# A change to a kernel

A Trainium2 kernel in raw Bass. Each change is traced through the code before it is run; then its result is given, and at the end why.

## The inputs

From the reference program:

~~~python
kernel_name = 'mk_seq_postln_d1_jaxref_r8_8f351b'
~~~

The reference program's inputs, by name, type and shape:

~~~text
L0_attn_x: float32 [8, 512, 128]
L0_attn_Wq: float32 [128, 1024]
L0_attn_Wk: float32 [128, 1024]
L0_attn_Wv: float32 [128, 1024]
L0_attn_Wo: float32 [1024, 128]
L0_attn_null_k: float32 [1, 16, 1, 64]
L0_attn_null_v: float32 [1, 16, 1, 64]
L0_attn_logit_scale: float32 [16]
L0_ffn_wg: float32 [32, 128]
L0_ffn_w1: float32 [32, 128, 128]
L0_ffn_w2: float32 [32, 128, 128]
L0_ffn_w3: float32 [32, 128, 128]
L0_ffn_sw1: float32 [128, 128]
L0_ffn_sw2: float32 [128, 128]
L0_ffn_sw3: float32 [128, 128]
~~~

## The kernel

This version passes the check below. Parts that the changes do not touch are left out, as marked.

~~~python
from contextlib import ExitStack
import concourse.bass as bass
from concourse import mybir
F32 = mybir.dt.float32
F16 = mybir.dt.float16
BF16 = mybir.dt.bfloat16
I32 = mybir.dt.int32
U32 = mybir.dt.uint32
ALU = mybir.AluOpType
ACT = mybir.ActivationFunctionType
AX = mybir.AxisListType.X
NB, T, C, H, D = 8, 512, 128, 16, 64
E, TOPK, NG = 32, 4, 8
N = NB * T
CAP = int(1.25 * N * TOPK / E)
NT = N // 128
ROW = 130
# ... lines 18 to 26 left out
PBUF = 3
# ... lines 28 to 32 left out
KQ_AT = (-11, -10, -10, -9)
V_AT = (0, -1)
X_AT = (-24, -18, -4)
# ... lines 36 to 51 stand in the diff
    return NE - NA + x_ if x_ < NA else x_ - NA
# ... lines 53 to 59 stand in the diff
          ("place",), ("place",), ("project v",), ("max", 1, 1), ("copy v",), ("place",)),
         (("pair", 0), ("project qk",), ("max", 0, 0), ("high qk",), ("pair", 2), ("max", 1, 0), ("copy qk",),
          ("place",), ("place",), ("place",), ("max", 0, 2), ("project v",), ("copy v",), ("place",)))
ORDER = (("max", 1, 2), ("take y",), ("place",), ("slow",), ("take y",), ("copy v",), ("project qk",), ("high p",),
         ("scores", 2), ("scores", 1), ("take y",), ("place",), ("place",), ("copy qk",), ("pair", 1), ("max", 0, 1),
# ... lines 65 to 81 left out
class Count:
    def __init__(self, sem):
        self.sem, self.n = sem, 0
    def up(self, by=1):
        self.n += by
        return (self.sem, self.n)
# ... lines 88 to 90 left out
    def wait_ge(self, sem, value):
        if sem is not None and self.met.get(sem.num, 0) < value:
            self.met[sem.num] = value
            self.e.wait_ge(sem, value)
def bank_for(half=None):
    return 7 if half is None else 6 + half
def columns(name, q, half=None):
# ... lines 98 to 102 left out
def span(half=None):
    return (0, 4) if half is None else (2 * half, 2 * half + 2)
def last_of(half):
    return half[0] if half else 1
def plan(count):
# ... lines 108 to 114 left out
    def step(*what):
        steps.append(what)
    def mark(name, *key, by, n=1):
        marks[(name, *key)] = c[by].up(n)
    taken, clock, free_at, free = False, 0, 0, ()
    def pause(n):
        until = clock + n
        while clock < until:
            yield
# ... lines 124 to 228 left out
    def max_pair(n, part, base):
        mx_base[n, part] = base
        store = {0: st_free, 2: mx_free, 5: pj_free}[base]
        step("max pair", n, part, base, store[0] + store[1])
        mark("mx_pe", n, part, by="c_mx")
        store[0] = store[1] = None
# ... lines 235 to 325 left out
    def finish(b, *half):
        whole = not half
        if whole:
            while ("xa", 4 * b + 3) not in marks:
# ... lines 330 to 336 stand in the diff
            if whole:
                yield from take()
            else:
                yield
        def unlock(*keys):
            if whole:
                release(*keys)
# ... lines 344 to 357 stand in the diff
                mark(f"{name} {h}", b, by="c_dv")
        part("stats", 0)
        yield
# ... lines 361 to 373 left out
        yield from wait(0)
        dv("normalize", by="c_na")
        yield from wait(1)
# ... lines 377 to 379 left out
        yield from wait(2)
# ... lines 381 to 383 left out
        yield from wait(3)
# ... lines 385 to 387 left out
        yield from wait(4)
        dv("logit max", by="c_dm")
        dv("logit shift", by="c_dm")
# ... lines 391 to 407 stand in the diff
        dv("weight sum")
        part("one hot", 0)
        yield
# ... lines 411 to 418 left out
        yield from wait(6)
# ... lines 420 to 422 left out
        yield from wait(7)
# ... lines 424 to 441 left out
        dv("payw")
        yield
        dv("kept")
# ... lines 445 to 456 stand in the diff
    def last_unit():
        b, u = NB - 1, 4 * NB - 1
        step("last turn", 0, pj_free[0])
# ... lines 460 to 469 left out
        for half in (0, 1):
# ... lines 471 to 474 left out
        for half in (0, 1):
# ... lines 476 to 479 left out
        for half in (0, 1):
            step("last out", half)
            mark("wo", u, half, by="c_pm")
        for half in (0, 1):
# ... lines 484 to 487 left out
    def scatter():
        if not left and ready:
            b = ready.pop(0)
            left.extend((b, q, k) for q in range(4) for k in range(4))
        if left:
            b, q, k = left.pop(0)
            step("scatter", b, q, k)
            mark("scat", b, q // 2, by=("c_sc0", "c_sc")[q // 2], n=16)
# ... lines 496 to 506 stand in the diff
        step("product", x_)
        step("outs", x_)
    def rows_out(x_):
        for k in range(5):
            step("rows out", x_, k)
# ... lines 512 to 517 left out
    def up(i):
        down()
        for name in ("dense up", "dense silu", "dense times"):
            step(name, i)
        begun.append(i)
    todo = {}
    def at(ms, fn, *args):
        todo.setdefault(ms, []).append((fn, args))
# ... lines 526 to 548 left out
    def place(*more):
# ... lines 550 to 600 left out
    for ms in range(-8, NH + 3):
# ... lines 602 to 610 left out
                fn(*args)
        qk, vv = pick(proj_qk), pick(proj_v)
# ... lines 613 to 623 stand in the diff
                place(slow)
            quick.append(row_max((ms + LM - 4) // 4))
            if ms < 0:
                while quick:
# ... lines 628 to 632 left out
        if 0 <= ms - 3 < NH:
            ys.append(take_y(ms - 3))
        for name, *args in EARLY[ms % 2] if ms < 0 else (ORDER, ORDER2, ORDER3, ORDER4)[ms % 4]:
            if name == "scores" and live:
                scores(ms, *args)
# ... lines 638 to 645 stand in the diff
            elif name == "pair" and mlive:
                part, *base = args
                max_pair((ms + LM) // 2 * 2, part, *(base or [0 if ms < 0 and len(mx_base) % 2 else 2]))
# ... lines 649 to 664 left out
            elif name in ("high qk", "copy qk"):
                for fn, args in qk:
                    {"high qk": proj_qk_high, "copy qk": proj_qk_copy}[name](*args)
            elif name == "scatter":
# ... lines 669 to 676 stand in the diff
        if ms - 3 >= 0 and (ms - 3) % 4 == 3:
            u = (ms - 3) // 4
# ... lines 679 to 681 left out
                    slow.append(finish(u // 4))
    while outq or slow:
# ... lines 684 to 781 stand in the diff
    down()
    return steps, marks, {name: x.sem for name, x in c.items()}
# ... lines 784 to 786 left out
def program(nc, ctx, x, Wq, Wk, Wv, Wo, null_k, null_v, logit_scale, wg, w1, w2, w3, sw1, sw2, sw3, out):
    def sb(name, shape, dt):
        return ctx.enter_context(nc.sbuf_tensor(name, shape, dt))
    def sem(name):
# ... lines 791 to 797 stand in the diff
    Q2 = sb("Q2", [128, 4, 2, 2, 512], F16)
    KH = sb("KH", [128, 2, 512], F16)
    KL = sb("KL", [128, 2, 512], F16)
    QH = sb("QH", [128, 2, 512], F16)
# ... lines 802 to 806 left out
    PH = sb("PH", [128, PBUF, 1280], F16)
    PL = sb("PL", [128, PBUF, 1280], F16)
# ... lines 809 to 825 left out
    X = sb("X", [128, 4, 128], F32)
    XR = sb("XR", [128, 4, 128], F32)
    XHL = sb("XHL", [128, 2, 1024], F16)
    X1 = sb("X1", [128, NT, 128], F32)
    X1T = sb("X1T", [128, 512], F32)
    PAY = sb("PAY", [128, 4, 4, ROW], F32)
# ... lines 832 to 851 left out
    RS = sb("RS", [128, 4], F32)
# ... lines 853 to 867 left out
    IFA = sb("IFA", [128, NT, 4], F32)
# ... lines 869 to 878 left out
    DF = sb("DF", [128, 4, 4], F32)
    DEST = sb("DEST", [128, 4, 4], I32)
# ... lines 881 to 887 stand in the diff
    XH, XL = XHL[:, :, 0:512], XHL[:, :, 512:1024]
    XS = BIG[:, 1024:1536].bitcast(F16)
# ... lines 890 to 894 left out
    steps, marks, s = plan(lambda name: Count(sem(name)))
    def at(*key):
        if key in marks:
            return marks[key]
        assert key[1] < 0, key
        return None, 0
    s_zero, s_const, s_k2z, s_k2 = sem("s_zero"), sem("s_const"), sem("s_k2z"), sem("s_k2")
    s_pay0, s_fill, s_dz0, s_ls, s_ls8, s_wqs = (sem(n) for n in ("s_pay0", "s_fill", "s_dz0", "s_ls", "s_ls8", "s_wqs"))
    s_wh, s_wl = sem("s_wh"), sem("s_wl")
    l_wk, l_wq, l_ls, l_nc, l_wv, l_wo, l_wg, l_sw = (
# ... lines 905 to 910 stand in the diff
    s_wsh, s_wsl, s_hid, s_sil, s_hs, s_o, s_oc = (
        sem(n) for n in ("s_wsh", "s_wsl", "s_hid", "s_sil", "s_hs", "s_o", "s_oc"))
    s_sh, s_sl = sem("s_sh"), sem("s_sl")
    l_set = [sem(f"l_set{j}") for j in range(NA + ND)]
    s_pair, s_add, s_ve, s_rs, s_nb, s_x2 = (sem(n) for n in ("s_pair", "s_add", "s_ve", "s_rs", "s_nb", "s_x2"))
    s_acc, s_xy = sem("s_acc"), sem("s_xy")
    s_kp, s_gw = sem("s_kp"), sem("s_gw")
    s_dup, s_dsil, s_dh, s_ddn, s_dacc = (sem(n) for n in ("s_dup", "s_dsil", "s_dh", "s_ddn", "s_dacc"))
    LAST = 4 * NB - 1
    x_b = x.rearrange("b (q p) c -> b p q c", p=128)
    def parts_of(name, b, half=None):
        if b < NB - 1:
            return ((name, b),)
        return tuple((name, b, h) for h in (0, 1) if half in (None, h))
# ... lines 925 to 948 left out
        return t[:, :, :, :, :].rearrange("p a b c d -> p (a b c d)").bitcast(F32)
    ph1, ph3, ph4, ph2 = flat(K1), flat(K2), flat(Q1), flat(Q2)
# ... lines 951 to 969 stand in the diff
        return t.rearrange("p (m n) -> p m n", m=3)
    def split_of(t):
        return t.bitcast(F16).rearrange("p (w n) -> p w n", w=2)
# ... lines 973 to 976 left out
    def unit_done(u):
        return tuple(("st", 4 * u + 3, seg) for seg in range(3))
# ... lines 979 to 990 left out
    def out_of(k):
        return PS[:, 3 + k // 4, 128 * (k % 4):128 * (k % 4) + 128]
    def gate_of(d, n0, n1):
        return GW[:, d, n0:n1] if d < ND else GA[:, d - ND, n0 - NT + 4:n1 - NT + 4]
# ... lines 995 to 1020 left out
    def tensor(e):
        w = Line(e)
        def bank_free(keys):
            for key in keys:
                w.wait_ge(*at(*key))
        def three(out, halves, m, x_of, free):
            high, low = halves[:, 0, 128 * m:128 * m + 128], halves[:, 1, 128 * m:128 * m + 128]
            for o, n in free:
                e.matmul(out(o, n), high, x_of(0, o, n), start=True, stop=False)
                e.matmul(out(o, n), high, x_of(1, o, n), start=False, stop=False)
            for o, n in free:
# ... lines 1032 to 1038 stand in the diff
                w.wait_ge(s_sl, SPLITS.index(x_) + 1)
            else:
                halves = EWS[(x_ - NA) % 4]
                w.wait_ge(s_wsh, x_ - NA + 1)
                w.wait_ge(s_wsl, x_ - NA + 1)
            w.wait_ge(s_sil, x_)
            w.wait_ge(s_hs, x_)
            if x_ == 0:
                for seg in range(3):
# ... lines 1048 to 1054 stand in the diff
            three(lambda o, n: PSF[:, 896 + o:896 + o + n], halves, 1, rows, ((128, 512),)).then_inc(s_hid, 1)
        def product(x_):
            if x_ < NA:
                w2_x = SETS[x_][0][:, 2, :]
                w.wait_ge(l_set[x_], 48)
            else:
                w2_x = EW[:, (x_ - NA) % 4, 2, :]
                w.wait_ge(l_w[(x_ - NA) % 4], 48 * ((x_ - NA) // 4 + 1))
            w.wait_ge(s_hs, x_ + 1)
            for tiles in (0, 1, 2, 3), (4,):
                w.wait_ge(s_oc, 5 * (x_ - 1) + tiles[-1] + 1)
                if x_ == 0 and tiles == (4,):
                    w.wait_ge(*at("y", NH - 1))
# ... lines 1068 to 1074 left out
        def dense_up(i):
            d, b = DENSE[i]
            w.wait_ge(s_sh, SPLITS.index(set_of(d)) + 1)
            w.wait_ge(s_sl, SPLITS.index(set_of(d)) + 1)
            w.wait_ge(l_xa[b], 16)
            w.wait_ge(s_dh, i)
            if i == 0:
                w.wait_ge(*at("xa", LAST, "first"))
# ... lines 1083 to 1099 left out
        for name, *a in steps:
# ... lines 1101 to 1179 left out
            elif name == "max pair":
# ... lines 1181 to 1190 left out
                for pp, q, c0 in tiles:
                    for ab in range(2):
                        rows = slice(64 * ab, 64 * ab + 64)
# ... lines 1194 to 1359 left out
        def begin(i):
            b, q0, q1 = parts[i]
            w.wait_ge(s_oc, 5 * NE)
            w.wait_ge(s_hs, NE)
            w.wait_ge(s_dacc, len(DENSE))
# ... lines 1365 to 1369 left out
        for i, (b, q0, q1) in enumerate(parts):
# ... lines 1371 to 1373 left out
            e.matmul(part, IDF[:, :], y_of(b)[:, q0:q1, 1, :], start=False, stop=True).then_inc(s_xy, 1)
            if i == 3:
                begin(8)
    def scalar(e):
        w = Line(e)
        def silu(x_):
            w.wait_ge(s_hid, 2 * x_ + 1)
            w.wait_ge(s_hs, x_ - 1)
            if x_ == 0:
                w.wait_ge(*at("yT", LAST - 1, 1))
            if x_ == 1:
# ... lines 1385 to 1391 stand in the diff
            if y_ == 2:
# ... lines 1393 to 1399 stand in the diff
            w.wait_ge(s_hid, 2 * (x_ - 3) if r >= 4 else 0)
            for key in projected:
                w.wait_ge(*at(*key))
            e.activation(EWS[r % 4][:, 0, :], EW[:, r % 4, 0:2, :].rearrange("p m n -> p (m n)"), ACT.Copy).then_inc(s_wsh, 1)
        def high_set(j):
            if j == SHARED:
                w.wait_ge(l_sw, 48)
                w.wait_ge(*at("ng", LAST))
            else:
                w.wait_ge(l_set[j], 48)
                for key in SETS[j][2]:
                    w.wait_ge(*at(*key))
            t, halves = (SW, SWS) if j == SHARED else SETS[j][0:2]
            e.activation(halves[:, 0, :], t[:, 0:2, :].rearrange("p m n -> p (m n)"), ACT.Copy).then_inc(s_sh, 1)
        def dense_silu(i):
            w.wait_ge(s_dup, 2 * i + 1)
            w.wait_ge(s_dh, i - 1)
            if i == 0:
                w.wait_ge(*at("lp", NH - 3))
            e.activation(DSIL[:, i % 2, :], PS[:, 5, :], ACT.Silu).then_inc(s_dsil, 1)
        for name, *a in steps:
            if name == "setup":
# ... lines 1422 to 1424 left out
                e.activation(WKH[:, :], wk_f, ACT.Copy).then_inc(s_wh, 1)
            elif name == "split q":
                w.wait_ge(s_wqs, 1)
                e.activation(WQH[:, :], wqs, ACT.Copy).then_inc(s_wh, 1)
# ... lines 1429 to 1516 left out
            elif name == "last r copy":
# ... lines 1518 to 1520 left out
                w.wait_ge(*at("wo", LAST - 4))
                e.activation(RT[0:16, t], PS[0:16, bank_for(half), 256:512], ACT.Copy).then_inc(s["c_am"], 1)
            elif name == "normalize":
# ... lines 1524 to 1531 left out
                for q in range(*span(*half)):
                    i = e.activation(X1[:, 4 * b + q, :], XA[:, b % 2, q, :], ACT.Identity, bias=SH1[:, q:q + 1],
                                     scale=RS[:, q:q + 1])
                i.then_inc(s["c_na"], 1)
            elif name == "x1 copy":
                b, *half = a
                q0, q1 = span(*half)
# ... lines 1539 to 1541 left out
                e.activation(X1T[:, t], PS[:, bank_for(*half), 256:512] if half else MISC, ACT.Copy).then_inc(s["c_am"], 1)
            elif name == "gate exp":
                b, *half = a
                q = slice(*span(*half))
                w.wait_ge(*at("logit shift", b, *half))
# ... lines 1547 to 1562 stand in the diff
                high_weights(*a)
            elif name == "silu":
                silu(*a)
# ... lines 1566 to 1569 left out
        for i, (b, q0, q1) in enumerate(parts):
# ... lines 1571 to 1578 left out
    def vector(e):
# ... lines 1580 to 1590 left out
        def low_weights(x_):
# ... lines 1592 to 1594 left out
            w.wait_ge(s_hid, 2 * (x_ - 3) if r >= 4 else 0)
            e.tensor_tensor(EWS[r % 4][:, 1, :], EW[:, r % 4, 0:2, :].rearrange("p m n -> p (m n)"), EWS[r % 4][:, 0, :],
                            ALU.subtract).then_inc(s_wsl, 1)
        def low_set(j):
            w.wait_ge(s_sh, SPLITS.index(j) + 1)
            w.wait_ge(*((l_sw, 48) if j == SHARED else (l_set[j], 48)))
            t, halves = (SW, SWS) if j == SHARED else SETS[j][0:2]
            e.tensor_tensor(halves[:, 1, :], t[:, 0:2, :].rearrange("p m n -> p (m n)"), halves[:, 0, :],
                            ALU.subtract).then_inc(s_sl, 1)
        def times(x_):
            w.wait_ge(s_hid, 2 * x_ + 2)
            w.wait_ge(s_sil, x_ + 1)
            w.wait_ge(s_o, rows_done(x_ - 2))
            if x_ == 0:
                for key in unit_done(LAST - 1):
                    w.wait_ge(*at(*key))
            e.tensor_tensor(HS[:, x_ % 2, :], PSF[:, 896:1536], SIL[:, x_ % 2, 0:640], ALU.mult).then_inc(s_hs, 1)
        def form_weights(k):
            d = WEIGHTS[k]
            for b in range(NB):
                for key in parts_of("kept", b) + parts_of("index float", b):
# ... lines 1616 to 1625 stand in the diff
            w.wait_ge(s_ddn, i - 1)
            if i == 0:
                for key in unit_done(LAST):
                    w.wait_ge(*at(*key))
            e.tensor_tensor(DH[:, i % 2, :], PS[:, 6, :], DSIL[:, i % 2, :], ALU.mult).then_inc(s_dh, 1)
        def before_in_batch(i):
            return max((k + 1 for k in range(i) if DENSE[k][1] == DENSE[i][1]), default=0)
        def dense_add(i):
# ... lines 1634 to 1641 stand in the diff
            if d == SHARED:
                x1b = X1[:, 4 * b:4 * b + 4, :].rearrange("p q c -> p (q c)")
                e.tensor_tensor(x1b, PS[:, 7, :], x1b, ALU.add).then_inc(s_dacc, 1)
                return
            w.wait_ge(s_gw, WEIGHTS.index(d) + 1)
# ... lines 1647 to 1651 left out
        for name, *a in steps:
            if name == "setup":
                e.memset(PAY[:, :, :, :], 0.0).then_inc(s_pay0, 1)
                w.wait_ge(s_pay0, 1)
                e.memset(pay_rows[:, :, 128:129].bitcast(I32), FAR).then_inc(s_fill, 1)
# ... lines 1657 to 1666 left out
                e.tensor_tensor(WKL[:, :], wk_f, WKH[:, :], ALU.subtract).then_inc(s_wl, 1)
# ... lines 1668 to 1831 left out
                e.tensor_scalar(VE[:, q], MV[:, q, 1], EPS, None, ALU.add).then_inc(s["c_dv"], 1)
            elif name == "logit max":
                b, *half = a
                q0, q1 = span(*half)
                w.wait_ge(*at("gate", b, *half))
                e.tensor_reduce(LMX[:, q0:q1], logits(*half), AX, ALU.max).then_inc(s["c_dm"], 1)
            elif name == "logit shift":
                b, *half = a
                q0, q1 = span(*half)
# ... lines 1841 to 1848 left out
                e.tensor_reduce(SM[:, q], powers(*half), AX, ALU.add).then_inc(s["c_dv"], 1)
# ... lines 1850 to 1853 left out
                e.tensor_reduce(GM[:, q, :].rearrange("p q g -> p (q g)"), g4(powers(*half)), AX, ALU.max).then_inc(s["c_dv"], 1)
# ... lines 1855 to 1860 left out
            elif name == "group drop":
                b, *half = a
                q0, q1 = span(*half)
# ... lines 1864 to 1866 left out
            elif name == "masked":
                b, *half = a
                q0, q1 = span(*half)
                drop = DROP[:, q0:q1, :].rearrange("p q g -> p (q g)").unsqueeze(2).broadcast_to((128, 8 * (q1 - q0), 4))
                w.wait_ge(*at("group drop", *a))
                e.tensor_tensor(g4(MS[:, q0:q1, :]), g4(powers(*half)), drop, ALU.subtract).then_inc(s["c_dv"], 1)
# ... lines 1873 to 1888 left out
                e.tensor_copy(chosen(b)[:, q, :], I8[:, q, 0:4]).then_inc(s["c_dv"], 1)
# ... lines 1890 to 1893 left out
                e.tensor_reduce(SW4[:, q], V8[:, q, 0:4], AX, ALU.add).then_inc(s["c_dv"], 1)
# ... lines 1895 to 1930 left out
            elif name in ("pick 0", "pick 1"):
# ... lines 1932 to 1934 left out
                for q in range(*span(h)):
                    if b == NB - 1:
                        place = PS[:, bank_for(h), columns("places", q, h)].unsqueeze(1).broadcast_to(wide)
# ... lines 1938 to 1948 left out
            elif name == "row":
# ... lines 1950 to 1954 left out
                e.tensor_scalar(OV[:, q, :], PK[:, q, :], float(CAP), float(FAR), ALU.is_ge,
                                ALU.mult).then_inc(s["c_dv"], 1)
            elif name == "dest":
# ... lines 1958 to 1960 left out
                for h in half or (0, 1):
                    w.wait_ge(*at("scat", b - 1, h))
                w.wait_ge(*at("filled", 0))
                e.tensor_tensor(DEST[:, q, :], DF[:, q, :], OV[:, q, :], ALU.add).then_inc(s["c_dv"], 1)
            elif name == "payw":
                b, *half = a
                q0, q1 = span(*half)
                w.wait_ge(*at("weight reciprocal", *a))
                for h in half or (0, 1):
                    w.wait_ge(*at("scat", b - 1, h))
                e.tensor_tensor(PAY[:, q0:q1, :, 129], V8[:, q0:q1, 0:4], RW[:, q0:q1].unsqueeze(2).broadcast_to((128, q1 - q0, 4)),
                                ALU.mult).then_inc(s["c_dv"], 1)
            elif name == "kept":
# ... lines 1974 to 1977 left out
                e.scalar_tensor_tensor(out=KW[:, 4 * b:4 * b + 4, :][:, q, :], in0=PK[:, q, :], scalar=float(CAP),
                                       in1=PAY[:, q, :, 129], op0=ALU.is_lt, op1=ALU.mult).then_inc(s["c_dv"], 1)
            elif name == "shift":
                b, half = a
                q = slice(*span(half))
                w.wait_ge(*at("power", *a))
# ... lines 1984 to 1999 stand in the diff
                low_weights(*a)
            elif name == "times":
                times(*a)
# ... lines 2003 to 2008 left out
        for i in range(len(parts) + 1):
            if i < len(parts):
                b, q0, q1 = parts[i]
# ... lines 2012 to 2016 left out
                e.tensor_tensor(sums_of(i, 0)[:, 0:n, :], PS[:, i % 8, 0:128 * n].rearrange("p (q c) -> p q c", c=128),
                                PR[:, i % 3, 0:n, :], ALU.add).then_inc(s_acc, 1)
# ... lines 2019 to 2035 left out
    def gpsimd(e):
# ... lines 2037 to 2052 left out
        for name, *a in steps:
# ... lines 2054 to 2100 left out
            elif name == "low p":
# ... lines 2102 to 2105 left out
                w.wait_ge(*at("pv", n - PBUF))
                e.tensor_tensor(PL[:, n % PBUF, :], PF[:, n % PBUF, :], PH[:, n % PBUF, :], ALU.subtract).then_inc(s["c_lp"], 1)
            elif name == "deviation":
                b, = a
                w.wait_ge(*at("aggregate", b))
                w.wait_ge(*at("normalize", b - 1))
                e.tensor_scalar(VE[:, :], MV[:, :, 1], EPS, None, ALU.add).then_inc(s_ve0, 1)
# ... lines 2113 to 2118 left out
            elif name == "power":
                b, half = a
                q = slice(*span(half))
# ... lines 2122 to 2128 stand in the diff
                for q in (2 * half, 2 * half + 1):
                    i = e.iota(PAY[:, q, :, 128:129].bitcast(I32), pattern=[[1, 4], [0, 1]], base=b * 2048 + 4 * q,
                               channel_multiplier=16)
                i.then_inc(s["c_pg"], 1)
            elif name == "scatter":
# ... lines 2134 to 2141 stand in the diff
                    out=xe[:, :] if b < NB - 1 else xe[0:(NE - NA) * CAP, :],
                    out_offset=bass.IndirectOffsetOnAxis(ap=DEST[:, q, k:k + 1], axis=0),
                    in_=PAY[:, q, k, :], in_offset=None, bounds_check=last_xe if b < NB - 1 else last_xe7,
                    oob_is_err=False).then_inc(s[("c_sc0", "c_sc")[q // 2]], 16)
# ... lines 2146 to 2155 stand in the diff
            w.wait_ge(l_y4[i], 16)
            w.wait_ge(s_acc, 2 * (i - 3) + 1)
            w.wait_ge(s_hs, NE)
            e.tensor_tensor(PR[:, i % 3, 0:q1 - q0, :], y_of(b)[:, q0:q1, 2, :], y_of(b)[:, q0:q1, 3, :],
                            ALU.add).then_inc(s_pair, 1)
# ... lines 2161 to 2163 left out
    def sync(e):
# ... lines 2165 to 2177 left out
        def load_ring(x_):
            r = x_ - NA
            if r < 4:
                for key in unit_done(LAST - 1):
                    w.wait_ge(*at(*key))
            else:
                w.wait_ge(s_o, rows_done(x_ - 4))
            for m, src in enumerate((w1, w3, w2)):
                e.dma_start(EW[:, r % 4, m, :], src[expert(x_)]).then_inc(l_w[r % 4], 16)
        def load_rows(x_):
            b = NB - 1 if x_ >= NA else NB - 2
            for key in unit_done(LAST - 1 if x_ < 4 else LAST):
                w.wait_ge(*at(*key))
# ... lines 2191 to 2200 stand in the diff
                w.wait_ge(*at("xsl" if b > 1 else "xT_pe", b - 1))
                e.dma_start(X[:, :, :], x_b[b]).then_inc(s["c_x"], 16)
            elif name == "setup":
# ... lines 2204 to 2276 left out
            elif name == "max row":
# ... lines 2278 to 2282 left out
                if u == 0:
                    rest_q(1)
                    w.wait_ge(*at("cp", 1, "q", 0))
                    w.wait_ge(*at("cp", 1, "q", 1))
# ... lines 2287 to 2304 stand in the diff
                    w.wait_ge(*at(*key))
                for m, src in enumerate((w1, w3, w2)):
                    e.dma_start(SETS[j][0][:, m, :], src[expert(j) if j < NA else NE + j - NA]).then_inc(l_set[j], 16)
            elif name == "load ring":
# ... lines 2309 to 2311 left out
        for i, (b, q0, q1) in enumerate(parts):
            for k in range(4):
                w.wait_ge(s_ys[k], 80 * len(range(k, NE, 4)))
            w.wait_ge(s_oc, 5 * NE)
            w.wait_ge(s_dacc, len(DENSE))
            f = slice(512 * q0, 512 * q1)
            e.dma_start(BUF[b][:, f], y4_b[b][:, f]).then_inc(l_y4[i], 16)
        for i, (b, q0, q1) in enumerate(parts):
            w.wait_ge(s_x2, i + 1)
            e.dma_start(out_b[b][:, q0:q1, :], result_of(i)[:, 0:q1 - q0, :]).then_inc(s_out[i], 16)
# ... lines 2322 to 2357 left out
~~~

## The check

Each version is built for the chip and then run in the instruction-level simulator with its race detector on. The run must end, and the outputs must be finite and agree with the reference within bounds. A version can fail by a data race, a semaphore race, a deadlock, NaN or inf, wrong values, a read of memory that it has not written, or a refusal by the build. The simulator fills memory that was never written with NaN and refuses most reads of bytes that still belong to an earlier tile. The race detector takes semaphore waits and drains, with what follows from them, as order. Queue order serves between TensorE's matmuls and transposes, except in the row-tile case below; on another engine it does not order a compute instruction's write after an earlier compute instruction's read, whatever the distance. It also counts as data races, when nothing orders them, two engines on one PSUM bank and 32-partition quadrant, reads included; two matmuls from different row tiles of one tiling mode into one bank and quadrant; and two Pool instructions in which different Q7 cores both read or both write the same 16 partitions, the cores being counted from each operand's start partition. A wait on an engine's compute instruction covers its earlier compute instructions. Most reads of SBUF or PSUM bytes last written under another tensor's name are refused, padding included.

## Change 1, to the kernel above

~~~diff
--- before.py
+++ after.py
@@ -36,16 +36,16 @@
 NULL_AT = 21
 LATE = LM
 NGP = 12
-ND = 2
+ND = 4
 NE = E - ND
-NA = 7
-LEAD = 4
+NA = 4
+LEAD = 3
 TAIL = 2
 SHARED = -1
 DENSE = ([(SHARED, b) for b in range(NB)] + [(d, b) for d in range(ND) for b in range(NB)]
          + [(ND + j, NB - 1) for j in range(NA)])
 WEIGHTS = list(range(ND + NA))
-SPLITS = [*range(NA), SHARED, *range(NA, NA + ND)]
+SPLITS = [0, SHARED, *range(1, NA + ND)]
 def set_of(d):
     return d if d == SHARED else NA + d if d < ND else d - ND
 def expert(x_):
@@ -53,7 +53,6 @@
 def before_in_batch(i):
     return max((k + 1 for k in range(i) if DENSE[k][1] == DENSE[i][1]), default=0)
 PAUSES = (26, 12, 4, 9, 3, 5, 5, 7)
-PAUSES_LATE = (10, 6, 3, 5, 2, 3, 3, 4)
 NH = 16 * NB
 SPARE_AT = 0
 EARLY = ((("max", 1, 2), ("pair", 1), ("project qk",), ("high qk",), ("max", 0, 1), ("copy qk",), ("place",),
@@ -330,7 +329,7 @@
                 yield
         def wait(k):
             if whole:
-                yield from pause((PAUSES if b < NB - 3 else PAUSES_LATE)[k])
+                yield from pause(PAUSES[k])
             else:
                 yield
         def bank():
@@ -344,14 +343,10 @@
         def dv(name, by="c_dv"):
             step(name, b, *half)
             mark(name, b, *half, by=by)
-        def rows(h):
-            step("x1 high", b, h)
-            mark("x1h", b, h, by="c_aj")
-            step("place numbers", b, h)
+        def payload(h):
+            step("payload", b, h)
+            mark("payx", b, h, by="c_aj")
             mark("payi", b, h, by="c_pg")
-        def low(h):
-            step("x1 low", b, h)
-            mark("x1l", b, h, by="c_dv")
         def part(name, h):
             if whole or half == (h,):
                 step(f"{name} {h}", b)
@@ -391,17 +386,12 @@
         unlock(("logit shift", b, *half))
         step("gate exp", b, *half)
         mark("ex", b, *half, by="c_aj")
-        if not whole:
-            rows(half[0])
+        for h in half:
+            payload(h)
         yield from wait(5)
         for name in ("group max", "group top", "group drop", "masked", "top", "top index"):
             dv(name)
             yield
-        if not whole:
-            low(half[0])
-            if half == (1,):
-                step("x1 store", b)
-                mark("xts", b, by="c_xts", n=16)
         dv("gate sum")
         dv("index float")
         yield
@@ -445,12 +435,8 @@
         yield
         if whole:
             for h in (0, 1):
-                rows(h)
+                payload(h)
                 yield
-                low(h)
-                yield
-            step("x1 store", b)
-            mark("xts", b, by="c_xts", n=16)
             ready.append(b)
             for h in (0, 1):
                 marks["dest", b, h], marks["payw", b, h] = marks["dest", b], marks["payw", b]
@@ -496,11 +482,12 @@
     def fill_rows(i):
         step("fill", i)
         mark("filled", 0, by="c_fill", n=16)
-    def load_x1t(b):
-        step("load x1t", b)
+    def x1_in(b):
+        step("x1 split", b)
+    def rows_in(x_):
+        if x_ < NE:
+            step("rows split", x_)
     def into(x_):
-        if x_ < NA:
-            step("set split", x_)
         step("hidden", x_)
         step("silu", x_)
     def out_of_expert(x_):
@@ -613,11 +600,11 @@
         vc, vcopies = vcopies, []
         run(pick(load_x, reload_x, fill_rows))
         if ms == NH - 3:
-            for j in range(4):
+            for j in range(NA + ND):
                 step("load set", j)
-            for b in range(6):
-                load_x1t(b)
-            for x_ in range(4):
+            for x_ in range(NA, NA + 4):
+                step("load ring", x_)
+            for x_ in range(NA):
                 step("load rows", x_)
         if (ms + LM - 4) % 4 == 0 and 0 <= (ms + LM - 4) // 4 < 4 * NB:
             while quick:
@@ -638,8 +625,6 @@
             elif name == "values" and ms == NH + 1:
                 if ("yc", 4 * NB - 1, 0) not in marks:
                     next(last)
-                    into(0)
-                    step("times", 0)
                 values(ms - 2, args)
             elif name in ("pair", "max") and args[name == "max"] == 2 and (ms + LM) % 4 < 2:
                 continue
@@ -669,8 +654,6 @@
                 scatter()
             elif name == "place":
                 place()
-                if ms > NH - LATE:
-                    scatter()
             elif name == "slow":
                 place(slow, slow) if ms >= NH - 14 else place(slow)
         assert not ys
@@ -684,98 +667,77 @@
         place(slow)
     while ready or left:
         scatter()
-    for j in (4, 5):
-        step("load set", j)
-        step("load rows", j)
-    for x_ in range(NA, NA + 4):
-        step("load ring", x_)
-    load_x1t(6)
-    for j in range(6, NA + ND):
-        step("load set", j)
+    step("set split", 0)
     halves = [finish(NB - 1, 0), finish(NB - 1, 1)]
     def upto(half, stage, part=None):
         key = (stage, NB - 1) if part else (stage, NB - 1, half)
         while key not in marks:
             next(halves[half])
-    out_of_expert(0)
-    rows_out(0)
     next(last)
-    into(1)
     upto(0, "power")
     next(last)
-    step("times", 1)
     upto(1, "stats 1", True)
     upto(0, "normalize")
     upto(1, "power")
-    out_of_expert(1)
-    rows_out(1)
-    into(2)
     upto(0, "x1t")
     upto(1, "normalize")
-    step("times", 2)
     upto(0, "payi")
     upto(1, "x1t")
-    out_of_expert(2)
-    rows_out(2)
-    into(3)
     upto(0, "hot mask 0", True)
-    step("times", 3)
     upto(1, "payi")
-    out_of_expert(3)
-    rows_out(3)
-    into(4)
+    rows_in(0)
+    rows_in(1)
     for half, gen in enumerate(halves):
         for _ in gen:
             pass
-        step("times", 4 + half)
-        out_of_expert(4 + half)
-        rows_out(4 + half)
-        into(5 + half)
         left.extend((NB - 1, q, k) for q in range(*span(half)) for k in range(4))
         while left:
             scatter()
+        if half == 0:
+            into(0)
+            step("set split", SHARED)
+            x1_in(0)
     for _ in last:
         pass
-    load_x1t(NB - 1)
-    for x_ in range(6, NA + 5):
+    for x_ in range(NA, 6):
         step("load rows", x_)
-    step("set split", SHARED)
-    step("times", 6)
-    out_of_expert(6)
-    rows_out(6)
-    for j in range(NA, NA + ND):
-        step("set split", j)
+    step("times", 0)
+    step("set split", 1)
+    x1_in(1)
+    x1_in(2)
+    rows_in(2)
+    splits = SPLITS[3:]
     forms = list(range(len(WEIGHTS)))
-    step("ring split", NA)
-    step("ring split", NA + 1)
     piece = 0
-    while piece < LEAD:
+    while piece < LEAD - 1:
         up(piece)
         piece += 1
-    into(NA)
-    step("times", NA)
-    for x_ in range(NA, NE):
-        if x_ + 5 < NE:
-            step("load rows", x_ + 5)
-        if x_ + 4 < NE:
-            step("load ring", x_ + 4)
-        if x_ + 2 < NE:
-            step("ring split", x_ + 2)
+    for x_ in range(NE):
+        if x_ + 1 < NE:
+            into(x_ + 1)
+            step("times", x_ + 1)
+        out_of_expert(x_)
+        rows_out(x_)
+        for b in range(3, NB):
+            if b == x_ + 3:
+                x1_in(b)
         for k in forms[0:2]:
             step("form", k)
         forms = forms[2:]
-        if x_ + 1 < NE:
-            into(x_ + 1)
-            step("times", x_ + 1)
-        due = LEAD + (len(DENSE) - TAIL - LEAD) * (x_ - NA + 1) // (NE - NA)
-        if piece < due:
-            up(piece)
-            piece += 1
-        out_of_expert(x_)
-        rows_out(x_)
+        for j in splits[0:1]:
+            step("set split", j)
+        splits = splits[1:]
+        if NA <= x_ + 2 < NE:
+            step("ring split", x_ + 2)
+        due = LEAD + (len(DENSE) - TAIL - LEAD) * (x_ + 1) // NE
         while piece < due:
             up(piece)
             piece += 1
+        rows_in(x_ + 3)
+        if NA + 4 <= x_ + 4 < NE:
+            step("load ring", x_ + 4)
+        if 6 <= x_ + 5 < NE:
+            step("load rows", x_ + 5)
     while piece < len(DENSE):
         up(piece)
         piece += 1
@@ -791,7 +753,6 @@
         return ctx.enter_context(nc.semaphore(name))
     xe = nc.dram_tensor("xe_rows", (E * CAP, ROW), F32, kind="Internal").ap()
     y4 = nc.dram_tensor("y_rows", (N * TOPK, C), F32, kind="Internal").ap()
-    x1_d = nc.dram_tensor("x1_rows", (N, 2 * C), F16, kind="Internal").ap()
     K1 = sb("K1", [128, 4, 2, 2, 512], F16)
     K2 = sb("K2", [128, 4, 2, 2, 512], F16)
     Q1 = sb("Q1", [128, 4, 2, 2, 512], F16)
@@ -881,7 +842,7 @@
     LS = sb("LS", [128, 3, 16], F32)
     SB2 = sb("SB2", [128, 3, 44], F32)
     KW = sb("KW", [128, NT, 4], F32)
-    KP = sb("KP", [128, ND, NT, 4], F32)
+    KP = sb("KP", [128, 2, NT, 4], F32)
     GW = sb("GW", [128, ND, NT], F32)
     GA = sb("GA", [128, NA, 4], F32)
     PS = ctx.enter_context(nc.psum_tensor("PS", [128, 8, 512], F32))
@@ -905,6 +866,7 @@
         sem(n) for n in ("l_wk", "l_wq", "l_ls", "l_nc", "l_wv", "l_wo", "l_wg", "l_sw"))
     s_ve0, s_rs0 = sem("s_ve0"), sem("s_rs0")
     HIGH = {"k": 1, "q": 2, "v": 3}
+    l_xt, s_rh, s_rl, s_xh, s_xl = [sem(f"l_xt{i}") for i in range(3)], sem("s_rh"), sem("s_rl"), sem("s_xh"), sem("s_xl")
     l_w, l_xe = [sem(f"l_w{i}") for i in range(4)], [sem(f"l_xe{i}") for i in range(6)]
     l_xa, l_y4 = [sem(f"l_xa{i}") for i in range(NB)], [sem(f"l_y4{i}") for i in range(NB + 1)]
     s_ys, s_out = [sem(f"s_ys{i}") for i in range(4)], [sem(f"s_out{i}") for i in range(NB + 1)]
@@ -951,19 +913,17 @@
     X1TA = ph3.bitcast(F16).rearrange("p (b w n) -> p b w n", b=NB, w=2)
     EW = ph1[:, 0:1536].rearrange("p (s w n) -> p s w n", s=4, w=3)
     HS = ph1[:, 1536:2816].rearrange("p (s n) -> p s n", s=2)
-    XI = ph1[:, 2816:2876].rearrange("p (s k r) -> p s k r", s=6, k=5)
+    XS16 = ph1[:, 2816:4096].bitcast(F16).rearrange("p (s w n) -> p s w n", s=2, w=2)
     DSIL = PF[:, 2, 0:1024].rearrange("p (s n) -> p s n", s=2)
     DH = ph4[:, 3072:4096].rearrange("p (s n) -> p s n", s=2)
-    XT = ph2[:, 0:3840].bitcast(F16).rearrange("p (s w n) -> p s w n", s=6, w=2)
+    XE = ph2[:, 0:3900].rearrange("p (s k r) -> p s k r", s=6, k=5)
+    XT = PL[:, :, :].rearrange("p s (w n) -> p s w n", w=2)
+    X1S = PH[:, :, 0:1024].rearrange("p s (w n) -> p s w n", w=2)
     SIL = Y[:, :, :, :].rearrange("p s a b -> p s (a b)")
     def rows_of(x_):
         o = 640 * ((x_ + 2) % 4)
         return BIG[:, o:o + 640].rearrange("p (k n) -> p k n", k=5)
-    xe_t = xe.bitcast(F16).rearrange("(e n) r -> e n r", e=E)
-    xe_i = xe.rearrange("(e k p) r -> e p k r", e=E, k=5)
-    x1_b = x1_d.rearrange("(b q p) r -> b p q r", b=NB, p=128)
-    XHI = PAY[:, :, :, 0:64].bitcast(F16)
-    XLO = PAY[:, :, :, 64:128].bitcast(F16)
+    xe_e = xe.rearrange("(e k p) r -> e p k r", e=E, k=5)
     def words(t):
         return t.rearrange("p a n -> p (a n)").bitcast(F32) if len(t.shape) == 3 else t.bitcast(F32)
     def three_of(t):
@@ -1032,7 +992,7 @@
                 i = e.matmul(out(o, n), low, x_of(0, o, n), start=False, stop=True)
             return i
         def hidden(x_):
-            w.wait_ge(l_xe[x_ % 6], 32 * (x_ // 6 + 1))
+            w.wait_ge(l_xt[x_ % 3], 16 * (x_ // 3 + 1))
             if x_ < NA:
                 halves = SETS[x_][1]
                 w.wait_ge(s_sh, SPLITS.index(x_) + 1)
@@ -1048,7 +1008,7 @@
                     w.wait_ge(*at("exp", NH - 1, seg))
                     for n in (NH - 2, NH - 1):
                         w.wait_ge(*at("mx", n, seg))
-            rows = lambda k, o, n: XT[:, x_ % 6, k, o:o + n]
+            rows = lambda k, o, n: XT[:, x_ % 3, k, o:o + n]
             three(lambda o, n: PSF[:, o:o + n], halves, 0, rows, ((512, 128),))
             three(lambda o, n: PSF[:, 896 + o:896 + o + n], halves, 1, rows, ((0, 128),))
             three(lambda o, n: PSF[:, o:o + n], halves, 0, rows, ((0, 512),)).then_inc(s_hid, 1)
@@ -1385,7 +1345,7 @@
                 w.wait_ge(*at("yT", LAST, 2))
             e.activation(SIL[:, x_ % 2, 0:640], PSF[:, 0:640], ACT.Silu).then_inc(s_sil, 1)
         def outs(y_):
-            w.wait_ge(l_xe[y_ % 6], 32 * (y_ // 6 + 1))
+            w.wait_ge(l_xe[y_ % 6], 16 * (y_ // 6 + 1))
             w.wait_ge(s_ys[y_ % 4], 80 * (y_ // 4))
             if y_ == 0:
                 w.wait_ge(*at("xh", NB - 1))
@@ -1393,7 +1353,7 @@
                 w.wait_ge(*at("wo", LAST, 1))
             for k in range(5):
                 w.wait_ge(s_o, 2 * y_ + (1 if k < 4 else 2))
-                e.activation(rows_of(y_)[:, k, :], out_of(k), ACT.Copy, scale=XI[:, y_ % 6, k, 1:2]).then_inc(s_oc, 1)
+                e.activation(rows_of(y_)[:, k, :], out_of(k), ACT.Copy, scale=XE[:, y_ % 6, k, 129:130]).then_inc(s_oc, 1)
         def high_weights(x_):
             r = x_ - NA
             w.wait_ge(l_w[r % 4], 48 * (r // 4 + 1))
@@ -1547,16 +1507,32 @@
                 if half:
                     w.wait_ge(*at("xa", LAST, 1))
                 e.activation(powers(*half), LG[:, q, :], ACT.Exp).then_inc(s["c_aj"], 1)
-            elif name == "x1 high":
+            elif name == "payload":
                 b, half = a
-                q0, q1 = span(half)
                 w.wait_ge(*at("scat", b - 1, half))
                 w.wait_ge(*at("filled", 0))
-                w.wait_ge(*at("xts", b - 1))
                 for key in parts_of("normalize", b, half):
                     w.wait_ge(*at(*key))
-                e.activation(XHI[:, q0:q1, :, :], X1[:, 4 * b + q0:4 * b + q1, :].unsqueeze(2).broadcast_to((128, 2, 4, 128)),
-                             ACT.Copy).then_inc(s["c_aj"], 1)
+                for q in (2 * half, 2 * half + 1):
+                    i = e.activation(PAY[:, q, :, 0:128], X1[:, 4 * b + q, :].unsqueeze(1).broadcast_to((128, 4, 128)),
+                                     ACT.Copy)
+                i.then_inc(s["c_aj"], 1)
+            elif name == "x1 split":
+                b, = a
+                for key in parts_of("normalize", b):
+                    w.wait_ge(*at(*key))
+                w.wait_ge(*at("pv", NH - 1))
+                w.wait_ge(l_xa[b - 3] if b >= 3 else None, 16)
+                e.activation(X1S[:, b % 3, 0, :], X1[:, 4 * b:4 * b + 4, :].rearrange("p q c -> p (q c)"),
+                             ACT.Copy).then_inc(s_xh, 1)
+            elif name == "rows split":
+                x_, = a
+                w.wait_ge(l_xe[x_ % 6], 16 * (x_ // 6 + 1))
+                w.wait_ge(l_xt[(x_ - 2) % 3] if x_ >= 2 else None, 16 * ((x_ - 2) // 3 + 1))
+                for key in unit_done(LAST):
+                    w.wait_ge(*at(*key))
+                e.activation(XS16[:, x_ % 2, 0, :].rearrange("p (k n) -> p k n", k=5), XE[:, x_ % 6, :, 0:128],
+                             ACT.Copy).then_inc(s_rh, 1)
             elif name == "set split":
                 high_set(*a)
             elif name == "ring split":
@@ -1616,10 +1592,10 @@
                     w.wait_ge(*at(*key))
             n0, number = (0, NE + d) if d < ND else (NT - 4, expert(d - ND))
             w.wait_ge(s_gw, k)
-            e.scalar_tensor_tensor(out=KP[:, d % ND, n0:, :], in0=IFA[:, n0:, :], scalar=float(number), in1=KW[:, n0:, :],
+            e.scalar_tensor_tensor(out=KP[:, k % 2, n0:, :], in0=IFA[:, n0:, :], scalar=float(number), in1=KW[:, n0:, :],
                                    op0=ALU.is_equal, op1=ALU.mult).then_inc(s_kp, 1)
             w.wait_ge(s_kp, k + 1)
-            e.tensor_reduce(gate_of(d, n0, NT), KP[:, d % ND, n0:, :], AX, ALU.add).then_inc(s_gw, 1)
+            e.tensor_reduce(gate_of(d, n0, NT), KP[:, k % 2, n0:, :], AX, ALU.add).then_inc(s_gw, 1)
         def dense_times(i):
             w.wait_ge(s_dup, 2 * i + 2)
             w.wait_ge(s_dsil, i + 1)
@@ -1634,8 +1610,7 @@
             d, b = DENSE[i]
             w.wait_ge(s_ddn, i + 1)
             for h in (0, 1):
-                w.wait_ge(*at("x1h", b, h))
-                w.wait_ge(*at("x1l", b, h))
+                w.wait_ge(*at("payx", b, h))
             for key in parts_of("xT1", b):
                 w.wait_ge(*at(*key))
             w.wait_ge(s_dacc, before_in_batch(i))
@@ -1984,16 +1959,21 @@
                 w.wait_ge(*at("normalize", b - 1))
                 e.scalar_tensor_tensor(out=SH1[:, q], in0=MV[:, q, 0], scalar=-1.0, in1=RS[:, q], op0=ALU.mult,
                                        op1=ALU.mult).then_inc(s["c_ps"], 1)
-            elif name == "x1 low":
-                b, half = a
-                q0, q1 = span(half)
-                w.wait_ge(*at("x1h", b, half))
-                w.wait_ge(*at("scat", b - 1, half))
-                w.wait_ge(*at("xts", b - 1))
-                for key in parts_of("normalize", b, half):
+            elif name == "x1 split":
+                b, = a
+                w.wait_ge(s_xh, b + 1)
+                for key in parts_of("normalize", b):
                     w.wait_ge(*at(*key))
-                e.tensor_tensor(XLO[:, q0:q1, :, :], X1[:, 4 * b + q0:4 * b + q1, :].unsqueeze(2).broadcast_to((128, 2, 4, 128)),
-                                XHI[:, q0:q1, 0, :].unsqueeze(2).broadcast_to((128, 2, 4, 128)), ALU.subtract).then_inc(s["c_dv"], 1)
+                w.wait_ge(l_xa[b - 3] if b >= 3 else None, 16)
+                e.tensor_tensor(X1S[:, b % 3, 1, :], X1[:, 4 * b:4 * b + 4, :].rearrange("p q c -> p (q c)"),
+                                X1S[:, b % 3, 0, :], ALU.subtract).then_inc(s_xl, 1)
+            elif name == "rows split":
+                x_, = a
+                w.wait_ge(s_rh, x_ + 1)
+                w.wait_ge(l_xe[x_ % 6], 16 * (x_ // 6 + 1))
+                w.wait_ge(l_xt[(x_ - 2) % 3] if x_ >= 2 else None, 16 * ((x_ - 2) // 3 + 1))
+                e.tensor_tensor(XS16[:, x_ % 2, 1, :].rearrange("p (k n) -> p k n", k=5), XE[:, x_ % 6, :, 0:128],
+                                XS16[:, x_ % 2, 0, :].rearrange("p (k n) -> p k n", k=5), ALU.subtract).then_inc(s_rl, 1)
             elif name == "set split":
                 low_set(*a)
             elif name == "ring split":
@@ -2122,7 +2102,7 @@
                 w.wait_ge(*at("epsilon", *a))
                 w.wait_ge(*at("normalize", b - 1))
                 e.tensor_tensor(RS[:, q], VE[:, q], MHALF[:, q], ALU.pow).then_inc(s["c_pg"], 1)
-            elif name == "place numbers":
+            elif name == "payload":
                 b, half = a
                 w.wait_ge(*at("scat", b - 1, half))
                 w.wait_ge(*at("filled", 0))
@@ -2134,8 +2114,7 @@
                 b, q, k = a
                 w.wait_ge(*at("dest", b, q // 2))
                 w.wait_ge(*at("payw", b, q // 2))
-                w.wait_ge(*at("x1h", b, q // 2))
-                w.wait_ge(*at("x1l", b, q // 2))
+                w.wait_ge(*at("payx", b, q // 2))
                 w.wait_ge(*at("payi", b, q // 2))
                 w.wait_ge(*at("filled", 0))
                 e.indirect_dma_start(
@@ -2146,10 +2125,10 @@
             elif name == "rows out":
                 x_, k = a
                 w.wait_ge(s_oc, 5 * x_ + k + 1)
-                w.wait_ge(l_xe[x_ % 6], 32 * (x_ // 6 + 1))
+                w.wait_ge(l_xe[x_ % 6], 16 * (x_ // 6 + 1))
                 w.wait_ge(*at("filled", 0))
                 e.indirect_dma_start(
-                    out=y4[:, :], out_offset=bass.IndirectOffsetOnAxis(ap=XI[:, x_ % 6, k, 0:1].bitcast(I32), axis=0),
+                    out=y4[:, :], out_offset=bass.IndirectOffsetOnAxis(ap=XE[:, x_ % 6, k, 128:129].bitcast(I32), axis=0),
                     in_=rows_of(x_)[:, k, :], in_offset=None, bounds_check=last_y4,
                     oob_is_err=False).then_inc(s_ys[x_ % 4], 16)
         for i, (b, q0, q1) in enumerate(parts):
@@ -2191,10 +2170,7 @@
             w.wait_ge(*at("scat", b, 0))
             w.wait_ge(*at("scat", b, 1))
             w.wait_ge(s_ys[(x_ - 6) % 4], 80 * ((x_ - 6) // 4 + 1) if x_ >= 6 else 0)
-            w.wait_ge(s_hid, 2 * (x_ - 5))
-            w.wait_ge(s_oc, 5 * (x_ - 5))
-            e.dma_start_transpose(XT[:, x_ % 6, :, :], xe_t[expert(x_)][:, 0:256]).then_inc(l_xe[x_ % 6], 16)
-            e.dma_start(XI[:, x_ % 6, :, :], xe_i[expert(x_)][:, :, 128:130]).then_inc(l_xe[x_ % 6], 16)
+            e.dma_start(XE[:, x_ % 6, :, :], xe_e[expert(x_)]).then_inc(l_xe[x_ % 6], 16)
         for name, *a in steps:
             if name == "load x":
                 b, = a
@@ -2287,18 +2263,22 @@
                     for sq, ab in ((A, 0), (B, 1)):
                         e.dma_start(Q2[A, 1, ab, :, :].rearrange("p a t -> p (a t)"),
                                     QL[sq, :, :].rearrange("p a t -> p (a t)")).then_inc(s["c_r1"], 16)
-            elif name == "x1 store":
+            elif name == "x1 split":
                 b, = a
-                for h in (0, 1):
-                    w.wait_ge(*at("x1h", b, h))
-                    w.wait_ge(*at("x1l", b, h))
-                e.dma_start(x1_b[b], PAY[:, :, 0, 0:128].bitcast(F16)).then_inc(s["c_xts"], 16)
-            elif name == "load x1t":
-                b, = a
+                w.wait_ge(s_xh, b + 1)
+                w.wait_ge(s_xl, b + 1)
                 for key in unit_done(LAST - 1 if b < 6 else LAST):
                     w.wait_ge(*at(*key))
-                w.wait_ge(*at("xts", b))
-                e.dma_start_transpose(X1TA[:, b, :, :], x1_d[b * 512:(b + 1) * 512, :]).then_inc(l_xa[b], 16)
+                e.dma_start_transpose(X1TA[:, b, :, :].rearrange("p w (q r) -> p (w q) r", r=128),
+                                      X1S[:, b % 3, :, :].rearrange("p w n -> p (w n)")).then_inc(l_xa[b], 16)
+            elif name == "rows split":
+                x_, = a
+                w.wait_ge(s_rh, x_ + 1)
+                w.wait_ge(s_rl, x_ + 1)
+                w.wait_ge(*at("pv", NH - 1))
+                w.wait_ge(s_hid, 2 * (x_ - 2))
+                e.dma_start_transpose(XT[:, x_ % 3, :, :].rearrange("p w (k r) -> p (w k) r", r=128),
+                                      XS16[:, x_ % 2, :, :].rearrange("p w n -> p (w n)")).then_inc(l_xt[x_ % 3], 16)
             elif name == "load set":
                 j, = a
                 for key in SETS[j][2]:
~~~

### Trace

1. Hunks in order.
- Constants: ND 2→4, NA 7→4, LEAD 4→3, so NE = 28. SPLITS becomes [0, SHARED, 1..7]. PAUSES_LATE goes.
- `finish`: `rows`/`low`/"x1 store" give way to `payload` (marks payx on c_aj, payi on c_pg).
- Planner: `x1_in` and `rows_in` replace `load_x1t`. Sets, ring and rows load at NH-3, and the tail loop is rewritten.
- Memory: DRAM x1_d goes. KP has 2 slots. New semaphores are l_xt, s_rh, s_rl, s_xh, s_xl. New views are XS16 (K1), XE (Q2), XT (PL) and X1S (PH).
- Tensor: `hidden` waits l_xt and reads XT slot x_%3.
- Scalar: `outs` scales from XE, plus "payload", "x1 split" and "rows split" high halves.
- Vector: KP slot k%2, `dense_add` waits payx, plus low halves of both splits.
- Pool: iota under "payload"; scatter and rows out use payx and XE.
- Sync: one row load per expert into XE, plus SBUF-to-SBUF transposes into X1TA and XT.

2. Shapes. ph1 has 8192 F16 = 4096 F32 words. XS16 takes 2816:4096, 1280 words = 2560 F16 = 2·2·640. XE needs 6·5·130 = 3900 words of ph2's 4096. PL gives 3 slots of 1280 = 2·640. X1S takes 1024 of each 1280-element PH slot, 2·512. KP keeps its size, and GW grows by 256 bytes while GA shrinks. The views fit.

3. Are the transposes legal? `X1S[:, b % 3, :, :]` is 128 × 1024 F16 and the output is 128 × 8 × 128. XS16 is 128 × 1280 and its output 128 × 10 × 128. The Trainium skill's DMA page asks for an HWDGE issuer, an SBUF destination, 2-byte dtype and partitions in multiples of 16; sync, SBUF, F16 and 128 meet these. All transposes sit on the sync stream, so no second transposing stream is added. These constraints are met.

4. First users of the reused memory. "x1 split" waits `at("pv", NH - 1)` before writing PH. The XT transpose also waits pv NH-1 before writing PL. "rows split" waits `unit_done(LAST)` before writing XS16. X1S slot reuse at b = 3 waits l_xa[0] ≥ 16, which means the first transpose has landed. XS16 reuse at x_ = 2 waits l_xt[0] ≥ 16. XT slot reuse at x_ = 3 waits s_hid ≥ 2, the finished hidden(0). These close. `None` as a semaphore is skipped by `if sem is not None`.

5. XE reuse at x_ = 6. `load_rows` waits s_ys[0] ≥ 80, from the five "rows out" of expert 0. Those wait s_oc, hence outs(0), product(0), hidden(0), l_xt[0], and both s_rh and s_rl. The split reads and the scale reads are therefore finished. This closes.

6. Split order. Issue order is set 0, SHARED, 1, then `SPLITS[3:]` = 2..7, one per trip. This agrees with the waits on `SPLITS.index(...) + 1`. Expert x_ = 2 is hidden by `into(2)` at trip 1, after set 2 split at trip 0. Expert 4 uses the ring: "ring split" 4 is issued at trip 2 and `into(4)` at trip 3. Rows 3 are split at trip 0, ahead of `into(3)` at trip 2. These close.

7. Does each dense piece follow the x1 split of its batch? DENSE has 8 + 4·8 + 4 = 44 entries, and its first eight are (SHARED, 0) to (SHARED, 7). `due = LEAD + (len(DENSE) - TAIL - LEAD) * (x_ + 1) // NE` = 3 + 39·(x_+1)//28. Before the loop, x1_in(0), x1_in(1) and x1_in(2) are issued, then up(0) and up(1), because `piece < LEAD - 1`.
- Trip 0: x1_in(3). due = 3 + 39//28 = 4, so up(2) and up(3). Batch 3 is split already.
- Trip 1: x1_in(4). due = 3 + 78//28 = 5, so up(4). Closed.
- Trip 2: x1_in(5). due = 3 + 117//28 = 3 + 4 = 7, so up(5) and up(6).
- Trip 3: x1_in(6), by `if b == x_ + 3`.
Thus up(6), whose entry is (SHARED, 6), enters the step list before x1_in(6).

8. Can the engines get past that inversion? `up` appends "dense up", "dense silu" and "dense times" at once. Tensor at dense_up(6) executes `w.wait_ge(l_xa[b], 16)` with b = 6. The printed incrementer of l_xa[6] is sync's "x1 split" 6 transpose, which waits `s_xh` ≥ 7. Splits 0 to 5 give s_xh = 6; the seventh is the scalar engine's "x1 split" 6.

Scalar goes through the same steps in order, so it first meets dense_silu(6), which executes `w.wait_ge(s_dup, 2 * i + 1)` = 13. The pair of waits 2i+1 and 2i+2 means two increments per dense up: pieces 0 to 5 supply 12, and the thirteenth must come from dense_up(6). The increment lines themselves are left out, but the wait values fix them.

The cycle is tensor dense_up(6) → l_xa[6] → sync transpose 6 → s_xh 7 → scalar x1 split 6, which stands behind dense silu 6 → s_dup 13 → tensor dense_up(6). The ScalarE queue is strict FIFO by the Trainium skill's tensor-engine page, so scalar cannot reach its later split.

9. Could another trip rescue it? The loop cannot issue x1_in(6) earlier: before it only 0, 1 and 2 are issued, and inside it each b has exactly one trip. `down()` is left out, but it cannot increment l_xa[6] without the transpose. The cycle stands on every schedule.

10. Remaining places. `payload` marks payx for both halves of every batch, and scatter waits payx, payi, payw and dest; PAY columns 0:128, 128 and 129 each have a writer. KP slot k%2 is rewritten after `s_gw` ≥ k, so its earlier reduce is done. High-set SHARED waits ("ng", LAST), whose producer is left out; no finding is drawn from it.

11. The space, transpose and slot-reuse checks close. The dense schedule does not: at trip x_ = 2 piece 6 asks for batch 6 one trip before its split, and scalar order closes the loop of waits. That is certain on every schedule, so the version is expected to hang.

Verdict before the run: it deadlocks (chance of passing: 3 in 100).

### Result

The version deadlocked.

~~~text
DeadlockException: Deadlock detected!
simulate(): machine quiescent with 17 timeline(s) still parked — deadlock:
  Core 0: ACT waits for PE, PE waits for SP, SP waits for ACT.
  Core 0: ACT is stuck at I-13557 (EventSemaphore, just before kernel.py:1379): s_dup (Sem247) is 12 and must be >= 13. PE I-9913 (Matmult, kernel.py:992) would add 1, but comes 2 instructions after I-9911, where PE is stuck; 75 more instructions would add to it.
  Core 0: PE is stuck at I-9911 (Matmult, kernel.py:989): l_xa6 (Sem196) is 0 and must be >= 16. SP I-20692 (DmaTransposeAnt, kernel.py:2272) would add 16, but comes 4 instructions after I-20686, where SP is stuck.
  Core 0: SP is stuck at I-20686 (EventSemaphore, just before kernel.py:2280): s_rh (Sem176) is 5 and must be >= 6. ACT I-13561 (Activation, kernel.py:1534) would add 1, but comes 3 instructions after I-13557, where ACT is stuck; 22 more instructions would add
~~~

## Trying a fix

Steps 7 and 8 hold: `s_dup` at 12 is ACT behind dense piece 6, `l_xa6` at 0 is PE there, `s_rh` at 5 is SP before transpose 6. Piece 7 at trip 3 precedes `x1_in(7)` likewise. Splits from batch 4 must come one trip sooner; the cut message adds nothing.

~~~diff
--- before.py
+++ after.py
@@ -720,5 +720,5 @@
         rows_out(x_)
         for b in range(3, NB):
-            if b == x_ + 3:
+            if b == x_ + 4 or (x_ == 0 and b == 3):
                 x1_in(b)
         for k in forms[0:2]:
~~~

Trip 0 now splits batches 3 and 4, and trips 1, 2 and 3 split 5, 6 and 7, each before the pieces of its trip. Slot reuse still waits for `l_xa[b - 3]`, whose transpose stands earlier on sync, so no new cycle appears. Memory and counts stay. The main risk is a race or wrong value after piece 6 that the deadlock hid, in left-out set placements or the final sums. Chance of passing: 72 in 100.

The patched version passed the check.

The run confirms that the deadlock is gone and that no race or wrong value showed behind it; the patched version was not run on a chip. The patch cures the fault and keeps the change. "Splits from batch 4 must come one trip sooner" is too wide: batches 4 and 5 were already split before pieces 4 and 5, and the inverted ones are 6 and 7. Delaying those two pieces through `due` was another place.

## Why change 1 failed

The rule comes from the code and the message: a step may not enter the list ahead of its own producer when one engine of the chain must pass the consumer before it reaches the producer. Before the change, `load_x1t` for all eight batches stood ahead of the first `up`, so no pace of the pieces could overtake it. A chip would hang too: the Trainium skill's tensor-engine page makes ScalarE's queue strict FIFO and keeps matmuls in program order.

The trace in hindsight. The forecast was right, and steps 7 and 8 decided it. Step 8 is incomplete on one edge: it runs the cycle through `s_xh` 7, whereas SP was parked before that, on `s_rh`, in "rows split" 5 behind the same blocked ACT queue. The result settles that the left-out `down()` does not rescue the order. Step 8 inferred two increments of `s_dup` per piece from the waits, with the increment lines left out; the count of 12 agrees. Step 6's order and the SHARED wait that step 10 left open held in the patched version, which keeps them.

To carry over. When producers and consumers are emitted by separate formulas in one step list that in-order engines share, tabulate both per trip and check that each batch's producer step is emitted before the first consumer that waits on it, wherever an engine of the producer's chain would otherwise have to pass that consumer's step first.
